# A change to a kernel

A Trainium2 kernel in Tile. Each change is traced through the code before it is run; then its result is given, and at the end why.

## The inputs

From the reference program:

~~~python
kernel_name = 'mk_adj_resnorm_d2_adj_512_36f99a'
def setup_inputs(seed: int = 0):
    np.random.seed(seed)
    _w = jnp.asarray
    def _rec_inputs():
        import jax
        import jax.numpy as jnp
        _gk = jax.random.key(seed)
        x = -0.0005207 + 1.001 * jax.random.normal(jax.random.fold_in(_gk, 1), (4096, 512), jnp.float32)
        _a = jax.random.bernoulli(jax.random.fold_in(_gk, 2), 0.000976562, (4096, 4096))
        adj = _a.astype(jnp.int32)
        return x, adj
    x, adj = _rec_inputs()
    def _L0_gnn_setup():
        import jax, jax.numpy as jnp
        import numpy as np
        N = 4096
        F_IN = 512
        F_OUT = 64
        HEADS = 8
        ALPHA = 0.2
        NEG_INF = -9000000000000000.0
        key = jax.random.key(seed)
        k1, k2, k3, k4 = jax.random.split(key, 4)
        x = jax.random.normal(k1, (N, F_IN), dtype=jnp.float32)
        adj = jax.random.randint(k2, (N, N), 0, 2, dtype=jnp.int32)
        limW = 1.414 * float(np.sqrt(6.0 / (F_IN + F_OUT)))
        lima = 1.414 * float(np.sqrt(6.0 / (2 * F_OUT + 1)))
        W = jax.random.uniform(k3, (HEADS, F_IN, F_OUT), minval=-limW, maxval=limW, dtype=jnp.float32)
        a = jax.random.uniform(k4, (HEADS, 2 * F_OUT), minval=-lima, maxval=lima, dtype=jnp.float32)
        return {'x': x, 'adj': adj, 'W': W, 'a': a}
    _L0_gnn_all = _L0_gnn_setup()
    _L0_gnn_in = {k: v for k, v in _L0_gnn_all.items() if k in ('W', 'a', )}
    del _L0_gnn_all
    def _L1_gnn_setup():
        import jax, jax.numpy as jnp
        import numpy as np
        N, D_IN, D_OUT = (8192, 512, 512)
        key = jax.random.key(seed)
        ks = jax.random.split(key, 8)
        scale_in = 1.0 / np.sqrt(D_IN)
        scale_cat = 1.0 / np.sqrt(2 * D_OUT)
        return {'x': jax.random.normal(ks[0], (N, D_IN), dtype=jnp.float32), 'adj': jax.random.randint(ks[1], (N, N), 0, 2, dtype=jnp.int32), 'W_self': jax.random.uniform(ks[2], (D_IN, D_OUT), jnp.float32, -scale_in, scale_in), 'b_self': jax.random.uniform(ks[3], (D_OUT,), jnp.float32, -scale_in, scale_in), 'W_nb': jax.random.uniform(ks[4], (D_IN, D_OUT), jnp.float32, -scale_in, scale_in), 'b_nb': jax.random.uniform(ks[5], (D_OUT,), jnp.float32, -scale_in, scale_in), 'W_comb': jax.random.uniform(ks[6], (2 * D_OUT, D_OUT), jnp.float32, -scale_cat, scale_cat), 'b_comb': jax.random.uniform(ks[7], (D_OUT,), jnp.float32, -scale_cat, scale_cat)}
    _L1_gnn_all = _L1_gnn_setup()
    _L1_gnn_in = {k: v for k, v in _L1_gnn_all.items() if k in ('W_self', 'b_self', 'W_nb', 'b_nb', 'W_comb', 'b_comb', )}
    del _L1_gnn_all
    return {
        "x": x,
        "adj": adj,
        "L0_gnn_W": _L0_gnn_in["W"],
        "L0_gnn_a": _L0_gnn_in["a"],
        "L1_gnn_W_self": _L1_gnn_in["W_self"],
        "L1_gnn_b_self": _L1_gnn_in["b_self"],
        "L1_gnn_W_nb": _L1_gnn_in["W_nb"],
        "L1_gnn_b_nb": _L1_gnn_in["b_nb"],
        "L1_gnn_W_comb": _L1_gnn_in["W_comb"],
        "L1_gnn_b_comb": _L1_gnn_in["b_comb"],
    }
~~~

## The kernel

This version passes the check below. Parts that the changes do not touch are left out, as marked.

~~~python
from contextlib import ExitStack
from itertools import chain
import concourse.bass as bass
import concourse.tile as tile
from concourse import mybir
from concourse.bass import ts
from concourse.masks import make_identity
from concourse._compat import with_exitstack
F32 = mybir.dt.float32
BF16 = mybir.dt.bfloat16
I8 = mybir.dt.int8
I32 = mybir.dt.int32
AF = mybir.ActivationFunctionType
OP = mybir.AluOpType
AX = mybir.AxisListType
PSUM = bass.MemoryType.PSUM
P = 128
# ... lines 18 to 32 left out
G = 4
# ... lines 34 to 36 left out
def kernel_body(
# ... lines 38 to 43 left out
    w_self: bass.AP,
    b_self: bass.AP,
    w_nb: bass.AP,
# ... lines 47 to 50 left out
):
    nc = tc.nc
    flag_pool = ctx.enter_context(tc.tile_pool(name="flag", bufs=1))
    flag = flag_pool.tile([1, 1], I32, name="flag")
    listed_layers(tc, flag, x, adj, w0, a0, w_self, b_self, w_nb, b_nb, w_comb, b_comb, out)
    fl = nc.values_load(flag[0:1, 0:1])
    with tc.If(fl > 0):
        dense_layers(tc, x, adj, w0, a0, w_self, b_self, w_nb, b_nb, w_comb, b_comb, out)
@with_exitstack
def listed_layers(
# ... lines 61 to 67 left out
    w_self: bass.AP,
    b_self: bass.AP,
    w_nb: bass.AP,
# ... lines 71 to 74 left out
):
    nc = tc.nc
    N, FIN = x.shape
    H, _, D = w0.shape
    NB = N // P
    FB = FIN // P
    HD = H * D
    HH = HD // 2
    FW = H + HD + H
    HW = FW // 2
    TW = H + HD
    SEG = 8
    SC = N // SEG
    RG = P // SEG
    NG = P // RG
    NH = 2
# ... lines 91 to 98 stand in the diff
    xt = tc.dram_tile([N, FIN], F32, name="xt")
    const = ctx.enter_context(tc.tile_pool(name="const", bufs=1))
    ps = ctx.enter_context(tc.tile_pool(name="ps", bufs=1, space=PSUM))
    small = ctx.enter_context(tc.tile_pool(name="small", bufs=3))
    nc.scalar.preload_act_table_set("natural_log_exp_and_others")
    ident = const.tile([P, P], F32, name="ident")
    make_identity(nc, ident)
    triu = const.tile([P, P], BF16, name="triu")
    nc.gpsimd.memset(triu, 1.0)
    nc.gpsimd.affine_select(
        out=triu, in_=triu, compare_op=OP.is_gt, fill=0.0, base=0, pattern=[[1, P]],
        channel_multiplier=-1,
    )
    iota = const.tile([P, KH * P + 1], F32, name="iota")
    nc.gpsimd.iota(
# ... lines 114 to 123 left out
    nc.vector.tensor_scalar(
        scale, scale, float(SHIFT // SC), float(1 << 23), OP.add, OP.mult
# ... lines 126 to 140 left out
    tmp_cm = tc.tile_pool(name="tmp", bufs=1)
    tmp = tmp_cm.__enter__()
# ... lines 143 to 153 left out
    nc.vector.tensor_scalar(isnt, pidx[0:2, 0:1], -1.0, 1.0, OP.mult, OP.add)
    nc.vector.tensor_scalar(c_hi, c_hi, isnt, None, OP.mult)
    nc.vector.scalar_tensor_tensor(
        cols[0:2, :], c_lo, pidx[0:2, 0:1], c_hi, OP.mult, OP.add
# ... lines 158 to 167 left out
    inv_n = const.tile([P, 1], F32, name="inv_n")
    nc.scalar.mul(inv_n, onec, 1.0 / N)
    xs = const.tile([P, NB, FIN], F32, name="xs")
    fmax = const.tile([P, NB, 1], F32, name="fmax")
    lst = const.tile([P, NB, KL + 2 + 1 + H], F32, name="lst")
    nc.vector.tensor_scalar(
        lst[:, :, KL + 2 : KL + 3], pidx[:, 0:1].unsqueeze(1).to_broadcast([P, NB, 1]), 1.0,
        None, OP.add,
# ... lines 176 to 184 left out
        lim, [[P, NE]], base=LE * P + 2, channel_multiplier=0,
        allow_small_or_imprecise_dtypes=True,
    )
    nc.vector.tensor_scalar(lim, lim, float(LX * P + 2), None, OP.min)
    idxe = const.tile([P, NE, KS], U32, name="idxe")
    idxl = const.tile([P, NE], U32, name="idxl")
    esl = const.tile([P, NE, 2], F32, name="esl")
    endl = const.tile([P, NE], F32, name="endl")
    m1 = const.tile([P, FB, HD], F32, name="m1")
    brow = const.tile([P, HD], F32, name="brow")
    tmp_cm.__exit__(None, None, None)
    def pads(wp):
        pad = wp.tile([P, FW], F32, name="row", bufs=2)
        nc.vector.memset(pad[0:1, 0:H], -BIG)
        nc.vector.memset(pad[0:1, H:FW], 0.0)
# ... lines 200 to 210 stand in the diff
    def load_bias():
        brw = small.tile([2 * FB, P], F32, name="brw", bufs=1)
        for k in range(2):
            nc.scalar.dma_start(
                brw[k * FB : (k + 1) * FB, :], (b_self, b_nb)[k].rearrange("(c p) -> c p", p=P)
# ... lines 216 to 246 stand in the diff
            nxt = turned(wr, c + 1, place(c + 1)) if c + 1 < FB else None
            mp = ps.tile([P, HD], F32, name="tp", bufs=1)
            for d in range(FB):
                nc.tensor.matmul(
# ... lines 251 to 257 stand in the diff
        bt = ps.tile([P, 2 * FB], F32, name="sm", bufs=2)
        nc.tensor.transpose(bt, brw, ident[0 : 2 * FB, 0 : 2 * FB])
        bcol = small.tile([P, 2 * FB], F32, name="bcol", bufs=1)
        nc.scalar.copy(bcol, bt)
        return bcol
    def fold_bias(loaded, bcol):
        for d in range(FB):
            nc.vector.scalar_tensor_tensor(
                brow, loaded[1][:, d, :], bcol[:, d : d + 1], brow, OP.mult, OP.add
            )
            yield
    def sum_bias():
        bp = ps.tile([P, HD], F32, name="sm", bufs=2)
        nc.tensor.matmul(bp, lhsT=ones, rhs=brow, start=True, stop=True)
        nc.scalar.copy(brow, bp)
# ... lines 273 to 287 stand in the diff
        for c in range(FB):
            nc.tensor.matmul(
                pw, lhsT=xT[:, c, :], rhs=w_sb[:, c, k * HW : (k + 1) * HW],
                start=(c == 0), stop=(c == FB - 1),
            )
        nc.vector.tensor_copy(row[:, k * HW : (k + 1) * HW], pw)
    def node_rest(b, row):
        nc.vector.tensor_copy(lst[:, b, KL + 3 :], row[:, TW:FW])
        nc.vector.tensor_reduce(
            fmax[:, b, 0:1], row[:, 0:H], AX.X, OP.max, apply_absolute_value=True
        )
# ... lines 299 to 312 stand in the diff
        for k in range(2):
            pq = ps.tile([1, HW], F32, name="sm", bufs=2)
            for c in range(FB):
                nc.tensor.matmul(
                    pq, lhsT=xm[:, c : c + 1], rhs=w_sb[:, c, k * HW : (k + 1) * HW],
                    start=(c == 0), stop=(c == FB - 1),
                )
            nc.vector.tensor_copy(
                mr[0:1, k * HH : (k + 1) * HH], pq[:, (1 - k) * H : (1 - k) * H + HH]
            )
            if k == 0:
                nc.vector.tensor_copy(mf, pq[:, 0:H])
                yield
        nc.gpsimd.dma_start(t0[1:2, 0:H], mf)
        nc.gpsimd.dma_start(t0[1:2, H:TW], mr[0:1, 0:HD])
        yield
# ... lines 329 to 336 left out
    def mask_adj(b, h):
        ab = masks[b, h] = bp.tile([P, NG // NH, SC], BF16, name="ab", bufs=3)
        nc.scalar.activation(
            ab, loads.pop((b, h)), AF.Relu, accum_out=asum[:, b, h : h + 1]
        )
    def key_bank(b):
        key = keys[b] = ps.tile(
            [P, SC], F32, name=("key", "nm")[b % 2], bufs=(1, 2)[b % 2]
        )
        if b not in FIRST:
            nc.scalar.copy(key, colf)
    def fold_adj(b, dp):
        key = keys[b]
        ab = [masks.pop((b, h)) for h in range(NH)]
        for k in range(0 if b in FIRST else 1, 3):
            for t in range(P // 32):
                nc.tensor.matmul(
                    key[ts(t, 32), :],
# ... lines 355 to 359 left out
        if b % G == 0:
            kks[b // G] = dp.tile([P, G, 3, NC], F32, name="kk", bufs=2)
    def max_keys(b):
        kk = kks[b // G][:, b % G, 0, :]
        key = keys.pop(b)
        for q in range(4):
            nc.vector.max(kk[:, q * 8 : (q + 1) * 8], key[:, ts(q, P)])
    def decode(b0, dp, place):
        bs = slice(b0, b0 + G)
        kk = kks.pop(b0 // G)
        for k in range(2):
            top = dp.tile([P, G, NC], I32, name="top", bufs=1)
# ... lines 372 to 375 left out
        yield
        kf = kk.rearrange("p g a c -> p (g a c)")
        ki = dp.tile([P, G * 3 * NC], I32, name="ki", bufs=1)
        nc.vector.tensor_copy(ki, kf)
        nc.vector.tensor_scalar(ki, ki, SC - 1, None, OP.bitwise_and)
        yield
        ke = dp.tile([P, G * 3 * NC], I32, name="ke", bufs=1)
        nc.vector.tensor_scalar(ke, kf.bitcast(I32), 23, None, OP.logical_shift_right)
        kj = dp.tile([P, G, 3 * NC], F32, name="kj", bufs=1)
        nc.vector.scalar_tensor_tensor(
            kj.rearrange("p g c -> p (g c)"), ke, float(SC), ki, OP.mult, OP.add
        )
        yield
        nb = dp.tile([P, G, KL], F32, name="nb", bufs=1)
        for g in range(G):
# ... lines 391 to 393 left out
            yield
        va = dp.tile([P, G, KL], F32, name="va", bufs=1)
        nc.vector.tensor_scalar(va, nb, float(SHIFT), None, OP.is_ge)
        nc.vector.tensor_reduce(deg[:, bs], va, AX.X, OP.add)
        L = lst[:, bs, :]
        nc.vector.scalar_tensor_tensor(
            L[:, :, 0:KL], nb, float(2 - SHIFT), va, OP.add, OP.mult
        )
        nc.vector.tensor_scalar(L[:, :, 0:1], L[:, :, 0:1], 1.0, None, OP.max)
        nc.vector.tensor_scalar(idx[:, bs, 0:K0], L[:, :, 0:K0], float(N + 1), None, OP.min)
        nx = dp.tile([P, G], BF16, name="nx", bufs=1)
        nc.vector.tensor_scalar(nx, deg[:, bs], float(K0), 0.0, OP.subtract, OP.max)
        dg = dp.tile([P, G], F32, name="dg", bufs=1)
        nc.vector.tensor_scalar(dg, deg[:, bs], 1.0, None, OP.max)
        nc.vector.reciprocal(L[:, :, KL + 1], dg)
        for k in range(3):
            yield
        po = ps.tile([P, G], F32, name="sm", bufs=2)
# ... lines 412 to 414 left out
        sts = []
        for b in range(b0, b0 + G):
            io, off, en = iota[:, 0 : KH * P], lst[:, b, KL : KL + 1], end[:, b : b + 1]
            lt = dp.tile([P, KH * P], F32, name="lt", bufs=1)
            st = place(b)
            nc.vector.tensor_scalar(lt, io, en, None, OP.is_lt)
            nc.vector.scalar_tensor_tensor(st, io, off, lt, OP.is_ge, OP.mult)
            sts.append(st)
            yield
        pe = ps.tile([P, G, KH, EX + H], F32, name="sm", bufs=2)
        for g in range(G):
            for k in range(KH):
                nc.tensor.matmul(
                    pe[:, g, k, :], lhsT=sts[g][:, ts(k, P)], rhs=lst[:, b0 + g, K0:],
# ... lines 429 to 438 stand in the diff
        nc.vector.tensor_tensor(
            kx, pidx.unsqueeze(1).to_broadcast([P, G, KH]), es[:, bs, :, KX], OP.subtract
        )
        jk = dp.tile([P, G * KH, KX], F32, name="jk", bufs=1)
        nc.vector.tensor_tensor(
            jk, iota[:, 0:KX].unsqueeze(1).to_broadcast([P, G * KH, KX]),
            kx.rearrange("p g k -> p (g k)").unsqueeze(2).to_broadcast([P, G * KH, KX]),
            OP.is_equal,
        )
        nc.vector.tensor_mul(
            jk, jk, es[:, bs].rearrange("p g k c -> p (g k) c")[:, :, 0:KX]
        )
        jx = dp.tile([P, G, KH], F32, name="jx", bufs=1)
        nc.vector.tensor_reduce(jx.rearrange("p g k -> p (g k)"), jk, AX.X, OP.add)
        nc.vector.tensor_scalar(idx[:, bs, K0:KS], jx, float(N + 1), None, OP.min)
        yield
        nc.vector.tensor_tensor(
            own[:, bs].rearrange("p g k c -> p (g k) c"),
            iota[:, 1 : P + 1].unsqueeze(1).to_broadcast([P, G * KH, P]),
            es[:, bs].rearrange("p g k c -> p (g k) c")[:, :, KX + 2 : KX + 3].to_broadcast(
                [P, G * KH, P]
# ... lines 460 to 462 left out
        yield
    def late_lists(dp, place):
# ... lines 465 to 469 left out
        nc.vector.tensor_reduce(nl, lv, AX.X, OP.add)
# ... lines 471 to 476 left out
        nc.vector.tensor_tensor(idxe, ie, ic, OP.mult)
        tl = dp.tile([P, NE, KL + 3], F32, name="tl", bufs=1)
        nc.vector.tensor_copy(tl, lst[:, 0:NE, 0 : KL + 3])
        yield
        po = ps.tile([P, NE], F32, name="sm", bufs=2)
# ... lines 482 to 484 left out
        for b in range(NE):
            lt = dp.tile([P, KH * P], F32, name="lt", bufs=1)
            nc.vector.tensor_scalar(lt[:, 0:P], iota[:, 0:P], endl[:, b : b + 1], None, OP.is_lt)
            nc.vector.scalar_tensor_tensor(
                place[:, b, :], iota[:, 0:P], tl[:, b, KL : KL + 1], lt[:, 0:P], OP.is_ge, OP.mult
            )
            if b % 2:
                yield
        pe = ps.tile([P, NE, KL + 3], F32, name="sm", bufs=2)
        for b in range(NE):
            nc.tensor.matmul(pe[:, b, :], lhsT=place[:, b, :], rhs=tl[:, b, :], start=True, stop=True)
# ... lines 496 to 508 left out
        nc.vector.tensor_reduce(jx, lv, AX.X, OP.add)
        nc.vector.tensor_scalar(idxl, jx, float(N + 1), None, OP.min)
        yield
    def owners(b, pool):
        s = pool.tile([P, KH, P], F32, name="own", bufs=4)
        for k in range(KH):
            E = es[:, b, k, :]
            nc.vector.tensor_scalar(
                s[:, k, :], iota[:, 1 : P + 1], E[:, KX + 2 : KX + 3],
                E[:, KX + 1 : KX + 2], OP.is_equal, OP.mult,
# ... lines 519 to 525 left out
    def gather_buffer(k):
        pool = ctx.enter_context(tc.tile_pool(name=f"gat{k}", bufs=1))
        return pool.tile([P, KS, TW], F32, name="g")
    def gather(table, b, g, at=None):
        for k in range(KS):
            rows_of(
                g[:, k, 0 : table.shape[1]], table, (idx if at is None else at)[:, b, k : k + 1]
# ... lines 533 to 538 left out
    G0, OWN, ST, E, DN, PR, Y, NM, MV, RS = ({} for _ in range(10))
    def a_owners(b, wp):
        OWN[b] = wp.tile([P, KH, P], F32, name="own", bufs=4)
        nc.scalar.copy(
            OWN[b].rearrange("p k c -> p (k c)"), own[:, b].rearrange("p k c -> p (k c)")
        )
    def a_owned(b, wp):
        ST[b] = wp.tile([P, KH, P], F32, name="st", bufs=2)
        nc.scalar.copy(ST[b].rearrange("p k c -> p (k c)"), of[:, b, :])
    def a_weights(b, wp):
# ... lines 549 to 551 left out
        nc.vector.scalar_tensor_tensor(e, e, SLOPE, e, OP.mult, OP.max)
    def a_exp(b):
        nc.scalar.activation(E[b], E[b], AF.Exp)
    def a_shared_sum(b):
        DN[b] = ps.tile([P, H], F32, name="sm", bufs=2)
# ... lines 557 to 561 left out
    def a_sum(b, wp):
        pd = DN[b]
        dn = DN[b] = wp.tile([P, H], F32, name="dn", bufs=2)
        nc.vector.tensor_reduce(
            dn, E[b][:, 0:K0, :].rearrange("p k h -> p h k"), AX.X, OP.add
# ... lines 567 to 569 left out
    def a_reach(b):
        PR[b] = ps.tile([P, KH, H], F32, name="sm", bufs=2)
# ... lines 572 to 575 left out
    def a_normed(b):
        e = E[b]
        w = E[b] = ps.tile([P, KS, H], F32, name="key", bufs=1)
        nc.vector.tensor_tensor(
            w[:, 0:K0, :], e[:, 0:K0, :], DN[b].unsqueeze(1).to_broadcast([P, K0, H]), OP.mult
        )
        nc.vector.tensor_mul(w[:, K0:KS, :], e[:, K0:KS, :], PR[b])
    def a_weigh(b, sl, to=None):
        gv = G0[b][:, sl, H:TW].rearrange("p k (h d) -> p k h d", h=H)
        nc.vector.tensor_tensor(
            gv if to is None else to.rearrange("p (k h d) -> p k h d", k=1, h=H), gv,
            E[b][:, sl].unsqueeze(3).to_broadcast([P, sl.stop - sl.start, H, D]), OP.mult,
        )
    def a_x(b):
        NM[b] = ps.tile([P, HD], F32, name="nm", bufs=2)
        nc.scalar.copy(NM[b], xs[:, b, :])
# ... lines 592 to 597 left out
    def a_adds(b, wp):
        yp = ps.tile([P, HD], F32, name="pw", bufs=2)
# ... lines 600 to 602 left out
        Y[b] = wp.tile([P, HD], F32, name="y", bufs=2)
        nc.vector.tensor_add(Y[b], yp, G0[b][:, 2, H:TW])
    def a_moments(b):
        mu = MV[b] = small.tile([P, 1], F32, name="ln_sum")
        nc.vector.scalar_tensor_tensor(
            Y[b], Y[b], 1.0, NM[b], OP.mult, OP.add, accum_out=mu
        )
    def root(b, wide):
        rs = RS[b] = small.tile([P, 1], F32, name="ln_rs")
        nc.scalar.activation(
            wide, Y[b], AF.Square, bias=MV[b], scale=-float(HD), accum_out=rs
        )
        nc.scalar.activation(rs, rs, AF.Ln, bias=eps, scale=1.0 / HD**3)
        nc.scalar.activation(rs, rs, AF.Exp, scale=-0.5)
        nc.scalar.mul(MV[b], MV[b], -1.0 / HD)
        nc.scalar.mul(MV[b], MV[b], rs)
    def norm(b, to):
        nc.scalar.activation(to, Y[b], AF.Identity, bias=MV[b], scale=RS[b])
    def a_z(b, xT, m2, wp):
        pz = ps.tile([P, HD], F32, name="pw", bufs=2)
        for c in range(FB):
            nc.tensor.matmul(
                pz, lhsT=xT[:, c, :], rhs=m2[:, c, :], start=(c == 0), stop=(c == FB - 1)
            )
        z = wp.tile([P, HD + 2 * H], F32, name="row", bufs=2)
        nc.scalar.copy(z[:, 0:HD], pz)
        nc.sync.dma_start(t1[2 + b * P : 2 + (b + 1) * P, :], z[:, 0:HD])
    def store_xT(b, xT):
        nc.sync.dma_start(xt[ts(b, P), :], xT.rearrange("p c r -> p (c r)"))
    def g_first(b, g):
        Y[b] = ps.tile([P, HD], F32, name="sm", bufs=2)
        nc.scalar.copy(Y[b], g[:, 0, 0:HD])
    def g_adds(b, g, wp):
        yp = Y[b]
        nc.vector.tensor_add(yp, yp, g[:, 1, 0:HD])
        Y[b] = wp.tile([P, HD], F32, name="y", bufs=2)
        nc.vector.tensor_add(Y[b], yp, g[:, 2, 0:HD])
    def g_bias(b):
        NM[b] = ps.tile([P, HD], F32, name="pw" if b % 2 else "nm", bufs=2)
        nc.scalar.copy(NM[b], brow)
    def load_xT(b, wp):
        xT = wp.tile([P, FB, P], F32, name="xT", bufs=2)
        nc.sync.dma_start(xT.rearrange("p c r -> p (c r)"), xt[ts(b, P), :])
        return xT
    def g_self(b, xT, m1):
        for c in range(FB):
            nc.tensor.matmul(
                NM[b], lhsT=xT[:, c, :], rhs=m1[:, c, :], start=False, stop=(c == FB - 1),
                skip_group_check=True,
            )
    def g_shared(b, g):
        for k in range(KH):
            nc.tensor.matmul(
                NM[b], lhsT=OWN[b][:, k, :], rhs=g[:, K0 + k, 0:HD],
                start=False, stop=(k == KH - 1), skip_group_check=True,
            )
    def g_late(b, gl, wq):
        ol = wq.tile([P, P], F32, name="ol", bufs=2)
        nc.vector.tensor_scalar(
            ol, iota[:, 1 : P + 1], esl[:, b, 1:2], esl[:, b, 0:1], OP.is_equal, OP.mult
# ... lines 663 to 666 left out
    def g_moments(b):
        yp = ps.tile([P, HD], F32, name="sm", bufs=2)
        nc.vector.scalar_tensor_tensor(
            yp, Y[b], lst[:, b, KL + 1 : KL + 2], NM[b], OP.mult, OP.add
        )
        mu = MV[b] = small.tile([P, 1], F32, name="ln_sum")
        nc.vector.scalar_tensor_tensor(
            Y[b], yp, 0.0, xs[:, b, :], OP.max, OP.add, accum_out=mu
        )
    def g_norm(b, wp):
        yo = wp.tile([P, HD + 2 * H], F32, name="row", bufs=2)
        root(b, yo[:, 0:HD])
        norm(b, yo[:, 0:HD])
        nc.sync.dma_start(out[ts(b, P), :], yo[:, 0:HD])
    ctx.enter_context(tc.manual_schedule())
    def some(todo):
# ... lines 683 to 690 stand in the diff
    own = oo.tile([P, NB, KH, P], U8, name="own8")
    dp_cm = tc.tile_pool(name="decode", bufs=1, side="right")
    dp = dp_cm.__enter__()
    bp_cm = tc.tile_pool(name="lists", bufs=1, side="right")
    bp = bp_cm.__enter__()
    colf = bp.tile([P, SC], F32, name="colf")
    nc.gpsimd.iota(
        colf, [[1, SC]], base=0, channel_multiplier=0, allow_small_or_imprecise_dtypes=True
    )
    ap_cm = tc.tile_pool(name="adj", bufs=1, side="right")
    ap = ap_cm.__enter__()
    xa_cm = tc.tile_pool(name="xa", bufs=1)
    xa = xa_cm.__enter__()
    w_sb = xa.tile([P, FB, FW], F32, name="w_sb")
    av = xs[:, NB - 8 : NB - 4, :]
    prs = xs[:, NB - 4 : NB, :]
    nc.scalar.dma_start(
        av[0:1, 0:2].rearrange("p k (h d) -> p k h d", h=H),
        a0.rearrange("h (k d) -> k h d", k=2).unsqueeze(0),
    )
    for h in range(H):
        nc.sync.dma_start(
            w_sb[:, :, H + h * D : H + (h + 1) * D], w0[h].rearrange("(c p) o -> p c o", p=P)
# ... lines 714 to 720 stand in the diff
    load_x(3)
    load_adj(1, ap)
    for b in range(4, XL):
# ... lines 724 to 737 stand in the diff
            by[:, a * HH : (a + 1) * HH].unsqueeze(1).to_broadcast([P, FB, HH]), OP.mult,
        )
    def summed(a, k, pr):
        f = k * TW + a * (H // 2)
        nc.vector.tensor_reduce(
            w_sb[:, :, f : f + H // 2], pr.rearrange("p c (h d) -> p c h d", d=D),
            AX.X, OP.add,
        )
    halves = [t.rearrange("p a (b c) -> p (a b) c", b=2) for t in (prs, av)]
    pr2, pr1 = halves[0][:, 0:FB], (halves[0][:, FB:], halves[1][:, FB:])
    for a in range(2):
        times(nc.gpsimd, a, pr1[a], av[:, 0])
    times(nc.vector, 0, pr2, pa[1])
    summed(0, 0, pr2)
    times(nc.vector, 1, pr2, pa[1])
# ... lines 753 to 767 stand in the diff
        if between is not None:
            fold_adj(between, dp)
            max_keys(between)
        node_half(w, 1, xT, w_sb, row)
        node_rest(w, row)
        store(w, row, nc.gpsimd)
        return row
    def on_own(b):
# ... lines 776 to 782 stand in the diff
    last = {}
    def store(w, row, eng=nc.scalar):
        eng.dma_start(t0[2 + w * P : 2 + (w + 1) * P, :], row[:, 0:TW])
    w, lists = 0, []
# ... lines 787 to 800 stand in the diff
                    mask_adj(b + 1, h)
            node_block(w, xT, None if k else b)
# ... lines 803 to 819 stand in the diff
    load_adj(LB + 1, ap)
# ... lines 821 to 827 stand in the diff
    xa_cm.__exit__(None, None, None)
    gps = [gather_buffer(0)]
    G0[0] = gather(t0, 0, gps[0])
    mask_adj(LB, 1)
    key_bank(LB + 1)
    fold_adj(LB, dp)
    max_keys(LB)
    for h in range(NH):
        mask_adj(LB + 1, h)
    for k in range(4):
        some(lists)
    fold_adj(LB + 1, dp)
    max_keys(LB + 1)
    ap_cm.__exit__(None, None, None)
    gps.append(gather_buffer(1))
    G0[1] = gather(t0, 1, gps[1])
# ... lines 844 to 853 stand in the diff
        some(lists)
    for k in range(12):
        next(m2s)
    lists = [decode(NB - G, dp, on_last)]
    for k in range(8):
        some(lists)
    def on(b):
        return 0 <= b < NB
    XT, G1 = {}, {}
    biased = fold_bias(loaded, bcol[:, FB:])
    for i in range(-2, NB + 1):
        if on(i):
            a_moments(i)
        if on(i - 1 + GA):
# ... lines 868 to 873 left out
        if i == -1:
            for k in range(2):
                next(m2s)
# ... lines 877 to 884 left out
        if on(i):
            root(i, xs[:, i, :])
        if on(i + 2):
            a_exp(i + 2)
        if on(i):
            norm(i, xs[:, i, :])
        if on(i - 1):
            a_z(i - 1, XT.pop(i - 1), m2, wp)
# ... lines 893 to 896 left out
            store_xT(i, XT[i])
        if on(i + 2):
            a_shared_sum(i + 2)
            a_sum(i + 2, wq)
        if i == -2:
            for k in range(2):
                next(m2s)
        if on(i + 1):
            a_shared(i + 1)
        if on(i + 3):
            a_owners(i + 3, wp)
        for k in range({1: 4, 2: 2, 3: 1, 4: 1, 5: 1, 6: 1}.get(i, 0)):
            some(lists)
        if i in (-1, 0):
# ... lines 911 to 916 stand in the diff
    fp_cm.__exit__(None, None, None)
    gps = [gps[(NB + b) % GA] for b in range(GA)]
    gps += [gather_buffer(k) for k in range(GA, GB)]
    gl = ctx.enter_context(tc.tile_pool(name="late", bufs=1)).tile([P, NE, HD], F32, name="gl")
    for b in range(GA, NE):
        G1[b] = gather_early(b, gps[b])
    for b in range(NE):
        gather_late(b, gl)
    for b in range(NE, GB):
        G1[b] = gather(t1, b, gps[b])
    xT = load_xT(0, wp)
    for b in range(2):
        OWN[b] = owners(b, wp)
    for b in range(2):
        g_bias(b)
        g_first(b, G1[b])
# ... lines 933 to 938 stand in the diff
        xT = nxt
    for b in range(2):
        g_late(b, gl, wq)
    g_bias(2)
    for b in range(2):
        OWN[b + 2] = owners(b + 2, wp)
    bad = small.tile([P, 4, NB], F32, name="bad", bufs=1)
    bsum = small.tile([P, 4], F32, name="bsum", bufs=1)
    nc.vector.tensor_reduce(
        bad[:, 0, :], lst[:, :, KL + 3 :], AX.X, OP.max, apply_absolute_value=True
    )
    nc.vector.tensor_scalar(bad[:, 0, :], bad[:, 0, :], FMAX, None, OP.is_gt)
    nc.vector.tensor_scalar(bad[:, 1, :], fmax[:, :, 0], FMAX, None, OP.is_gt)
    nc.vector.tensor_scalar(bad[:, 2, :], end, float(KH * P), None, OP.is_gt)
    nc.vector.memset(bad[:, 3, :], 0.0)
    nc.vector.tensor_scalar(bad[:, 3, 0:NE], endl, float(P), None, OP.is_gt)
    nc.vector.tensor_reduce(bsum[:, 0:1], bad.rearrange("p a b -> p (a b)"), AX.X, OP.add)
    nc.vector.tensor_reduce(bsum[:, 2:3], asum.rearrange("p a b -> p (a b)"), AX.X, OP.add)
    nc.vector.tensor_reduce(bsum[:, 3:4], deg, AX.X, OP.add)
    nc.vector.tensor_sub(bsum[:, 1:2], bsum[:, 2:3], bsum[:, 3:4])
    for b in range(NB):
# ... lines 960 to 964 left out
        if b + 2 < NB:
            nxt = load_xT(b + 3, wp) if b + 3 < NB else None
            g_self(b + 2, xT, m1)
            xT = nxt
        if b + 3 < NB:
            g_bias(b + 3)
        if b > 0:
            g_norm(b - 1, wp)
        if b > 1:
            g_adds(b, G1[b], wq)
            if b + GB < NB:
                G1[b + GB] = gather(t1, b + GB, gps[b % GB])
            if b + 2 < NB:
                OWN[b + 2] = owners(b + 2, wp)
        g_moments(b)
        if b == 4:
            pf = ps.tile([1, 2], F32, name="sm", bufs=2)
            nc.tensor.matmul(pf, lhsT=onec, rhs=bsum[:, 0:2], start=True, stop=True)
            fl = small.tile([1, 2], F32, name="fl", bufs=1)
# ... lines 984 to 989 stand in the diff
    tc: tile.TileContext,
    x: bass.AP,
    adj: bass.AP,
    w0: bass.AP,
    a0: bass.AP,
    w_self: bass.AP,
    b_self: bass.AP,
    w_nb: bass.AP,
    b_nb: bass.AP,
    w_comb: bass.AP,
    b_comb: bass.AP,
    out: bass.AP,
):
    nc = tc.nc
    N, FIN = x.shape
    H, _, D = w0.shape
    NB = N // P
    FB = FIN // P
    JC = 1024
    NJ = N // JC
    JB = JC // P
    IG = 512
    NG = N // IG
    IB = IG // P
    D1 = D + 1
    HH = H // 2
    maskT_d = [
        [tc.dram_tile([P, JB, IG], I8, name=f"maskT_{c}_{g}") for g in range(NG)] for c in range(NJ)
# ... lines 1018 to 1021 left out
    const = ctx.enter_context(tc.tile_pool(name="const", bufs=1))
# ... lines 1023 to 1039 left out
    def layer_norm(y, dst, small):
# ... lines 1041 to 1048 left out
        for k in range(IB):
            nc.vector.tensor_scalar(
                dst[:, k, :], y[:, k, :], mv[:, k, 0:1], rs[:, k : k + 1], OP.subtract, OP.mult
            )
    with tc.tile_pool(name="wh", bufs=1) as whp:
        wh = whp.tile([P, NB, H, D1], F32, name="wh")
        nc.vector.memset(wh[:, :, :, D : D + 1], 1.0)
        with (
            tc.tile_pool(name="p0c", bufs=1) as p0c,
            tc.tile_pool(name="p0", bufs=3) as p0,
            tc.tile_pool(name="p0ps", bufs=2, space=PSUM) as ps,
            tc.tile_pool(name="p0cs", bufs=1, space=PSUM) as ps1,
        ):
            w_sb = p0c.tile([P, FB, H, D], F32, name="w_sb")
            for h in range(H):
                nc.scalar.dma_start(w_sb[:, :, h, :], w0[h].rearrange("(c p) o -> p c o", p=P))
# ... lines 1065 to 1067 left out
            for b in range(NB):
                xb = p0.tile([P, FIN], F32, name="xb")
                nc.sync.dma_start(xb, x[ts(b, P), :])
                tp = ps.tile([P, FB, P], F32, name="tp")
                for c in range(FB):
                    nc.tensor.transpose(tp[:, c, :], xb[:, ts(c, P)], ident)
                xT = p0.tile([P, FB, P], F32, name="xT")
                nc.scalar.copy(xT, tp)
                pw = ps.tile([P, H, D], F32, name="pw")
                for c in range(FB):
                    nc.tensor.matmul(
                        pw, lhsT=xT[:, c, :], rhs=w_sb[:, c], start=(c == 0), stop=(c == FB - 1)
                    )
                nc.scalar.copy(wh[:, b, :, 0:D], pw)
                for k, f in ((0, f1), (1, f2)):
                    pr = p0.tile([P, H, D], F32, name="pr")
                    nc.vector.tensor_mul(pr, wh[:, b, :, 0:D], a_sb[:, :, k * D : (k + 1) * D])
                    nc.vector.tensor_reduce(f[:, b, :], pr, AX.X, OP.add)
# ... lines 1086 to 1093 left out
                if b % JB == JB - 1:
                    j = b // JB
                    fr = p0.tile([H, JC], F32, name="fr")
                    for g in range(JC // 512):
                        tf = ps.tile([H, 512], F32, name="tf")
                        for k in range(4):
                            nc.tensor.transpose(
                                tf[:, ts(k, P)], f2[:, j * JB + g * 4 + k, :], ident
                            )
                        nc.scalar.copy(fr[:, ts(g, 512)], tf)
                    nc.scalar.dma_start(f2_d[j], fr)
            for k in range(2):
                nc.scalar.copy(csum[:, k * HH : (k + 1) * HH, :], cs[k])
        nc.vector.tensor_scalar(f2_08, f2, 1.0 - SLOPE, None, OP.mult)
        nc.vector.tensor_scalar(f2_02, f2, SLOPE, None, OP.mult)
        with (
            tc.tile_pool(name="p1c", bufs=1) as p1c,
            tc.tile_pool(name="p1b", bufs=2) as p1b,
            tc.tile_pool(name="p1", bufs=3) as p1,
            tc.tile_pool(name="p1ps", bufs=4, space=PSUM) as ps,
            tc.tile_pool(name="p1pt", bufs=2, space=PSUM) as pst,
        ):
            fm = p1c.tile([P, NB, H, NJ], F32, name="fm")
            dgc = p1c.tile([P, NB, NJ], F32, name="dgc")
            for c in range(NJ):
                f2b = p1b.tile([P, H, JC], F32, name="f2b")
                nc.scalar.dma_start(f2b, f2_d[c].partition_broadcast(P))
                for g in range(NG):
                    stage = p1b.tile([P, JB, IG], I8, name="stage")
                    for k in range(IB):
                        b = g * IB + k
                        at = p1.tile([P, JC], I32, name="at", bufs=4)
                        nc.sync.dma_start(at, adj[ts(b, P), ts(c, JC)])
# ... lines 1127 to 1131 left out
                        nc.scalar.activation(
                            jk, mk, AF.Identity, accum_out=dgc[:, b, c : c + 1]
                        )
                        tp = ps.tile([P, JB, P], BF16, name="tpm")
                        for q in range(JB):
                            nc.tensor.transpose(tp[:, q, :], mk[:, ts(q, P)], identb)
                        nc.scalar.activation(
                            stage[:, :, ts(k, P)], tp, AF.Identity, bias=neg1, scale=2.0
                        )
                        for h in range(H):
                            jv = p1.tile([P, JC], BF16, name="jv", bufs=2)
                            nc.vector.tensor_tensor_reduce(
                                jv, ng, f2b[:, h, :], 1.0, -3e38, OP.add, OP.max,
# ... lines 1145 to 1149 left out
            nc.vector.tensor_reduce(dg, dgc, AX.X, OP.add)
# ... lines 1151 to 1156 left out
            nc.scalar.copy(zs, tz)
            nc.sync.dma_start(dg_d, zs)
            mx = p1c.tile([P, NB, H], F32, name="mx")
            nc.vector.tensor_reduce(mx, fm, AX.X, OP.max)
            nc.vector.tensor_add(mx, mx, f1)
            nc.vector.scalar_tensor_tensor(mx, mx, SLOPE, mx, OP.mult, OP.max)
            ab = p1c.tile([P, NB, 2, H], F32, name="ab")
            nc.vector.tensor_sub(ab[:, :, 0, :], f1, mx)
            nc.vector.scalar_tensor_tensor(ab[:, :, 1, :], f1, SLOPE, mx, OP.mult, OP.subtract)
            for g in range(NG):
                ta = pst.tile([2 * H, IG], F32, name="tab")
                for k in range(IB):
                    nc.tensor.transpose(
                        ta[:, ts(k, P)],
# ... lines 1171 to 1174 left out
                nc.scalar.copy(sa, ta)
                nc.scalar.dma_start(ab_d[g], sa)
        x1p = ctx.enter_context(tc.tile_pool(name="x1", bufs=1, side="right"))
        x1 = x1p.tile([P, NB, FIN], F32, name="x1")
        with (
            tc.tile_pool(name="p2m", bufs=6) as pm,
            tc.tile_pool(name="p2b", bufs=2) as pb,
            tc.tile_pool(name="p2e", bufs=5) as pe,
            tc.tile_pool(name="p2s", bufs=2) as sm,
            tc.tile_pool(name="p2ps", bufs=3, space=PSUM) as ps,
            tc.tile_pool(name="p2pt", bufs=2, space=PSUM) as pst,
        ):
            for g in range(NG):
                mt = []
                for c in range(NJ):
                    m = pm.tile([P, JB, IG], I8, name="mt")
# ... lines 1191 to 1198 left out
                for h in range(H):
# ... lines 1200 to 1204 left out
                    acc = ps.tile([D1, IG], F32, name="acc")
                    for j in range(NB):
                        e = pe.tile([P, IG], F32, name="e")
                        nc.vector.scalar_tensor_tensor(
                            e, abb[:, 0, :], f2_08[:, j, h : h + 1], abb[:, 1, :], OP.add, OP.max
                        )
                        nc.vector.scalar_tensor_tensor(
                            e, mt[j // JB][:, j % JB, :], BIG, e, OP.mult, OP.min
# ... lines 1213 to 1216 left out
                    oT = sm.tile([D1, IG], F32, name="oT")
                    nc.scalar.copy(oT, acc)
                    to = pst.tile([P, IB, P], F32, name="to")
                    for k in range(IB):
                        nc.tensor.transpose(to[:, k, 0:D1], oT[:, ts(k, P)], ident[:D1, :D1])
                    rd = sm.tile([P, IB, 1], F32, name="rd")
                    nc.vector.reciprocal(rd, to[:, :, D : D + 1])
                    nc.vector.tensor_tensor(
# ... lines 1225 to 1227 left out
                        OP.mult,
                    )
                for k in range(IB):
                    xr = sm.tile([P, FIN], F32, name="xr")
                    nc.sync.dma_start(xr, x[ts(g * IB + k, P), :])
                    nc.vector.tensor_add(xg[:, k, :], xg[:, k, :], xr)
                layer_norm(xg, xg, sm)
    with (
        tc.tile_pool(name="p3w", bufs=1) as pw,
        tc.tile_pool(name="p3m", bufs=2) as pm,
        tc.tile_pool(name="p3", bufs=2) as p3,
        tc.tile_pool(name="p3a", bufs=1, space=PSUM) as psa,
        tc.tile_pool(name="p3ps", bufs=2, space=PSUM) as ps,
    ):
        ws = pw.tile([P, FB, FIN], F32, name="ws")
        nc.scalar.dma_start(ws, w_self.rearrange("(c p) o -> p c o", p=P))
        wn = pw.tile([P, FB, FIN], F32, name="wn")
        nc.scalar.dma_start(wn, w_nb.rearrange("(c p) o -> p c o", p=P))
        wc = pw.tile([P, 2 * FB, FIN], F32, name="wc")
        nc.scalar.dma_start(wc, w_comb.rearrange("(c p) o -> p c o", p=P))
        bc = pw.tile([P, FIN], F32, name="bc")
# ... lines 1249 to 1252 left out
        tb = ps.tile([P, 2 * FB], F32, name="mm")
# ... lines 1254 to 1256 left out
        for g in range(NG):
# ... lines 1258 to 1265 left out
            for c in range(NJ):
                mu = pm.tile([P, JB, IG], I8, name="mu")
                nc.sync.dma_start(mu, maskT_d[c][g])
                mf = pm.tile([P, JB, IG], F32, name="mf")
                nc.vector.tensor_scalar(mf[:, 0 : JB // 2], mu[:, 0 : JB // 2], 0.0, None, OP.max)
                nc.scalar.activation(mf[:, JB // 2 :], mu[:, JB // 2 :], AF.Relu)
                for q in range(JB):
                    j = c * JB + q
                    for f in range(FB):
                        nc.tensor.matmul(
                            acc[f],
                            lhsT=x1[:, j, ts(f, P)],
# ... lines 1278 to 1284 left out
            xT = p3.tile([P, FB, IG], F32, name="x1T", bufs=1)
            for f in range(FB):
                tp = ps.tile([P, IB, P], F32, name="mm")
                for k in range(IB):
                    nc.tensor.transpose(tp[:, k, :], x1[:, g * IB + k, ts(f, P)], ident)
                nc.scalar.copy(xT[:, f, :], tp)
            cb = p3.tile([P, 2 * FB, IG], F32, name="cb", bufs=1)
            for s, (w, src) in enumerate(((ws, xT), (wn, agT))):
                for d in range(FB):
                    pc = ps.tile([P, IG], F32, name="mm")
                    for f in range(FB):
                        nc.tensor.matmul(
                            pc,
                            lhsT=w[:, f, ts(d, P)],
# ... lines 1299 to 1304 left out
            y = p3.tile([P, IB, FIN], F32, name="y")
            for k in range(IB):
                po = ps.tile([P, FIN], F32, name="po")
                for q in range(2 * FB):
                    nc.tensor.matmul(
                        po,
                        lhsT=cb[:, q, ts(k, P)],
                        rhs=wc[:, q, :],
# ... lines 1313 to 1316 left out
                nc.vector.scalar_tensor_tensor(
                    y[:, k, :], y[:, k, :], 0.0, x1[:, g * IB + k, :], OP.max, OP.add
                )
            layer_norm(y, y, p3)
            nc.sync.dma_start(out[ts(g, IG), :].rearrange("(k p) d -> p k d", p=P), y)
# ... lines 1322 to 1354 left out
~~~

## The check

Each version is built for the chip and then run in the instruction-level simulator with its race detector on. The run must end, and the outputs must be finite and agree with the reference within bounds. A version can fail by a data race, a semaphore race, a deadlock, NaN or inf, wrong values, a read of memory that it has not written, or a refusal by the build. The simulator fills memory that was never written with NaN and refuses most reads of bytes that still belong to an earlier tile. Tile gives a tile its slot at its first write; tiles of one tag take their slots in the order in which the code first writes them, while other ready work may be reordered; a deadlock over slots is found when the kernel is built.

## Change 1, to the kernel above

~~~diff
--- before.py
+++ after.py
@@ -91,8 +91,9 @@
     XL = 8
     NC = 32
     EX = KX + 2 + 1
-    AHEAD = (14, 19)
+    AHEAD = (3, 7)
     FIRST = (0, 1, 3)
+    EARLY = NB - 3
     LB = NB - 2
     t0 = tc.dram_tile([N + 2, TW], F32, name="t0")
     t1 = tc.dram_tile([N + 2, HD], F32, name="t1")
@@ -200,11 +201,9 @@
         nc.scalar.dma_start(t0[0:1, :], pad[0:1, 0:TW])
         nc.scalar.dma_start(t1[0:1, :], pad[0:1, H:TW])
         nc.scalar.dma_start(t1[1:2, :], pad[0:1, H:TW])
-    def load_fold(k, w, fp, eng):
-        wr = fp.tile([P, FB, HD], F32, name="wr")
-        eng.dma_start(wr, w.rearrange("(c p) o -> p c o", p=P))
-        wc = fp.tile([P, FB, HD], F32, name="wc")
-        eng.dma_start(
+    def load_fold(k, w, wr, wc):
+        nc.sync.dma_start(wr, w.rearrange("(c p) o -> p c o", p=P))
+        nc.sync.dma_start(
             wc, w_comb[k * HD : (k + 1) * HD, :].rearrange("(c p) o -> p c o", p=P)
         )
         return wr, wc
@@ -216,31 +215,12 @@
             )
         return brw
     def turned(wr, c, wT):
-        tp = ps.tile([P, FB, P], F32, name="sm", bufs=2)
+        tp = ps.tile([P, FB, P], F32, name="key", bufs=1)
         for d in range(FB):
             nc.tensor.transpose(tp[:, d, :], wr[:, c, ts(d, P)], ident)
         nc.scalar.copy(wT, tp.rearrange("p c r -> p (c r)"))
         return wT.rearrange("p (c r) -> p c r", c=FB)
-    def fold_halves(loaded, m, place):
-        wr, wc = loaded
-        wT = turned(wr, 0, place(0))
-        yield
-        for c in range(FB):
-            for k in range(2):
-                mp = ps.tile([P, HD], F32, name="nm", bufs=2)
-                for d in range(2 * k, 2 * k + 2):
-                    nc.tensor.matmul(
-                        mp, lhsT=wT[:, d, :], rhs=wc[:, d, :], start=(d == 2 * k),
-                        stop=(d == 2 * k + 1),
-                    )
-                if k == 0:
-                    nc.scalar.copy(m[:, c, :], mp)
-                else:
-                    nc.vector.tensor_add(m[:, c, :], m[:, c, :], mp)
-                    if c + 1 < FB:
-                        wT = turned(wr, c + 1, place(c + 1))
-                yield
-    def fold_quarters(loaded, m, place):
+    def fold_weights(loaded, place):
         wr, wc = loaded
         wT = turned(wr, 0, place(0))
         for c in range(FB):
@@ -251,7 +231,7 @@
                     mp, lhsT=wT[:, d, :], rhs=wc[:, d, :], start=(d == 0), stop=(d == FB - 1)
                 )
                 if d == FB - 1:
-                    nc.scalar.copy(m[:, c, :], mp)
+                    nc.scalar.copy(wr[:, c, :], mp)
                 yield
             wT = nxt
     def bias_columns(brw):
@@ -273,15 +253,21 @@
     def load_x(b, eng=nc.sync):
         if b < NB:
             eng.dma_start(xs[:, b, :], x[ts(b, P), :])
-    def sum_x(b, xacc):
-        if b < NB:
-            nc.gpsimd.tensor_tensor(xacc, xacc, xs[:, b, :], OP.add)
-    def transposed(b, wp, tag="tp"):
-        tp = ps.tile([P, FB, P], F32, name=tag, bufs=1)
+    def transposed(b, wp, sums=None, only=False):
+        tp = ps.tile([P, FB, P], F32, name="tp", bufs=1)
         for c in range(FB):
             nc.tensor.transpose(tp[:, c, :], xs[:, b, ts(c, P)], ident)
-        t = wp.tile([P, FB, P], F32, name="xT", bufs=2)
-        nc.scalar.copy(t, tp)
+        if only:
+            t = tp
+        else:
+            t = wp.tile([P, FB, P], F32, name="xT", bufs=2)
+        if sums is None or b >= EARLY and not only:
+            nc.scalar.copy(t, tp)
+        else:
+            for c in range(FB):
+                nc.scalar.activation(
+                    t[:, c, :], tp[:, c, :], AF.Copy, accum_out=sums[:, c, b : b + 1]
+                )
         return t
     def node_half(b, k, xT, w_sb, row):
         pw = ps.tile([P, HW], F32, name="pw", bufs=2)
@@ -299,14 +285,10 @@
         nc.gpsimd.tensor_copy(
             f1s[:, b, 0:K0, :], lst[:, b, KL + 3 :].unsqueeze(1).to_broadcast([P, K0, H])
         )
-    def mean_row(w_sb, xacc, wp):
-        pm = ps.tile([P, FB], F32, name="sm", bufs=2)
-        for c in range(FB):
-            nc.tensor.matmul(
-                pm[:, c : c + 1], lhsT=xacc[:, ts(c, P)], rhs=inv_n, start=True, stop=True
-            )
+    def mean_row(w_sb, sums, wp):
         xm = small.tile([P, FB], F32, name="xm", bufs=1)
-        nc.vector.tensor_copy(xm, pm)
+        nc.vector.tensor_reduce(xm, sums, AX.X, OP.add)
+        nc.vector.tensor_scalar(xm, xm, 1.0 / N, None, OP.mult)
         yield
         mr = wp.tile([P, FW], F32, name="row", bufs=2)
         mf = small.tile([1, H], F32, name="mf", bufs=1)
@@ -429,10 +411,7 @@
                     start=True, stop=True,
                 )
         for g in range(G):
-            if b0 + 2 * G < LB:
-                nc.gpsimd.tensor_copy(of[:, b0 + g, :], sts[g])
-            else:
-                nc.scalar.copy(of[:, b0 + g, :], sts[g])
+            nc.scalar.copy(of[:, b0 + g, :], sts[g])
         nc.vector.tensor_copy(es[:, bs], pe[:, :, :, 0:EX])
         nc.vector.tensor_copy(f1s[:, bs, K0:KS, :], pe[:, :, :, EX:])
         kx = dp.tile([P, G, KH], F32, name="kx", bufs=1)
@@ -683,8 +662,12 @@
         for p in todo:
             next(p, None)
     wp = ctx.enter_context(tc.tile_pool(name="work", bufs=1))
+    fc_cm = tc.tile_pool(name="foldc", bufs=1, side="right")
+    fc = fc_cm.__enter__()
     fp_cm = tc.tile_pool(name="fold", bufs=1, side="right")
     fp = fp_cm.__enter__()
+    def weight(pool, name):
+        return pool.tile([P, FB, HD], F32, name=name)
     oo_cm = tc.tile_pool(name="owners", bufs=1, side="right")
     oo = oo_cm.__enter__()
     of = oo.tile([P, NB, KH * P], U8, name="of")
@@ -714,7 +697,6 @@
         )
     load_x(0, nc.scalar)
     brw = load_bias()
-    loaded = load_fold(0, w_self, fp, nc.sync)
     load_x(1)
     load_adj(0, ap)
     load_x(2)
@@ -724,14 +706,13 @@
         load_x(b)
     nc.vector.memset(brow, 0.0)
     nc.scalar.dma_start(brow[0:1, :], b_comb.rearrange("(a o) -> a o", a=1))
-    xacc = xa.tile([P, FIN], F32, name="xacc")
-    nc.gpsimd.memset(xacc, 0.0)
+    sums = xa.tile([P, FB, NB], F32, name="sums")
     pa = []
     for k in range(2):
         pa.append(ps.tile([P, HD], F32, name=("sm", "key")[k], bufs=(2, 1)[k]))
         nc.tensor.matmul(pa[k], lhsT=ones[0:1, :], rhs=av[0:1, k], start=True, stop=True)
     nc.scalar.copy(av[:, 0], pa[0])
-    xT = transposed(0, wp)
+    xT = transposed(0, wp, sums)
     def times(eng, a, pr, by):
         eng.tensor_tensor(
             pr, w_sb[:, :, H + a * HH : H + (a + 1) * HH],
@@ -753,15 +734,10 @@
     summed(1, 0, pr2)
     summed(0, 1, pr1[0])
     summed(1, 1, pr1[1])
-    m1s = fold_halves(loaded, m1, lambda c: xs[:, (NB - 12, NB - 11, NB - 4, NB - 3)[c], :])
-    next(m1s)
     key_bank(0)
     for h in range(NH):
         mask_adj(0, h)
     bcol = bias_columns(brw)
-    biased = fold_bias(loaded, bcol[:, 0:FB])
-    for b in range(XL // 2):
-        sum_x(b, xacc)
     def node_block(w, xT, between=None):
         row = wp.tile([P, FW], F32, name="row", bufs=2)
         node_half(w, 0, xT, w_sb, row)
@@ -776,7 +752,7 @@
         return wp.tile([P, KH * P], F32, name="own", bufs=4)
     def on_last(b):
         if b % G == 0:
-            last[0] = fp.tile([P, FB, HD], F32, name="wc").rearrange(
+            last[0] = weight(fc, "wc").rearrange(
                 "p c (k r) -> p (c k) r", k=2
             )
         return last[0][:, b % G, :]
@@ -787,14 +763,13 @@
     for b in range(LB - 1):
         for k in range(1 + (b in AHEAD)):
             load_x(w + k + XL)
-            sum_x(w + k + XL // 2, xacc)
         load_adj(b + 2, ap)
         if b == 4:
             pads(wp)
         for k in range(2):
             some(lists)
         for k in range(1 + (b in AHEAD)):
-            nxt = transposed(w + 1, wp)
+            nxt = transposed(w + 1, wp, sums)
             if k == 0:
                 key_bank(b + 1)
                 for h in range(NH):
@@ -803,17 +778,15 @@
             w, xT = w + 1, nxt
         for k in range(2):
             some(lists)
-        if b == 0 or b % 2:
-            next(m1s, None)
-        if 1 <= b <= 4:
-            next(biased)
         if b == 16:
             lates = late_lists(dp, fp.tile([P, FB * HD // P, P], F32, name="wr"))
         if b >= 16:
             next(lates, None)
-        if b == 25:
-            pieces = mean_row(w_sb, xacc, wp)
-        if b >= 25:
+        if b in (23, 24, 25):
+            transposed(EARLY + b - 23, wp, sums, True)
+        if b == 26:
+            pieces = mean_row(w_sb, sums, wp)
+        if b >= 26:
             next(pieces, None)
         if b % G == G - 1:
             lists = [decode(b + 1 - G, dp, on_own)]
@@ -821,7 +794,8 @@
     node_block(w, xT)
     key_bank(LB)
     mask_adj(LB, 0)
-    loaded = load_fold(1, w_nb, fp, nc.sync)
+    m2 = weight(fp, "wr")
+    loaded = load_fold(1, w_nb, m2, weight(fc, "wc"))
     fold_adj(LB - 1, dp)
     max_keys(LB - 1)
     some(lists)
@@ -844,10 +818,9 @@
     bp_cm.__exit__(None, None, None)
     wq = ctx.enter_context(tc.tile_pool(name="work2", bufs=1))
     gps += [gather_buffer(k) for k in range(2, GA)]
-    m2 = loaded[0]
-    m2s = fold_quarters(
-        loaded, m2, lambda c: wp.tile([P, FW], F32, name="row", bufs=2)[:, 0:FIN]
-    )
+    def place(c):
+        return wp.tile([P, FW], F32, name="row", bufs=2)[:, 0:FIN]
+    m2s = fold_weights(loaded, place)
     a_owners(0, wp)
     a_owned(0, wq)
     for k in range(7):
@@ -911,6 +884,12 @@
             for k in range(2):
                 next(biased)
         if i == 7:
+            loaded = load_fold(0, w_self, m1, weight(fc, "wc"))
+        if 16 <= i < 20:
+            if i == 16:
+                biased = fold_bias(loaded, bcol[:, 0:FB])
+            next(biased)
+        if i == 20:
             sum_bias()
     dp_cm.__exit__(None, None, None)
     oo_cm.__exit__(None, None, None)
@@ -933,6 +912,8 @@
         g_shared(b, G1[b])
         g_adds(b, G1[b], wq)
         G1[b + GB] = gather(t1, b + GB, gps[b])
+    for _ in fold_weights(loaded, place):
+        pass
     for b in range(2):
         nxt = load_xT(b + 1, wp)
         g_self(b, xT, m1)
@@ -984,6 +965,7 @@
             nc.vector.tensor_scalar(fl, pf, 0.0, None, OP.not_equal)
             nc.vector.tensor_add(flag, fl[:, 0:1], fl[:, 1:2])
     g_norm(NB - 1, wp)
+    fc_cm.__exit__(None, None, None)
 @with_exitstack
 def dense_layers(
     ctx: ExitStack,
~~~

### Trace

1. Hunks in order.
   - Constants: `AHEAD = (3, 7)`, `EARLY = NB - 3` (29; N=4096, P=128, NB=32).
   - `load_fold`: takes destination tiles and issues on sync.
   - `turned`: PSUM tag "sm" becomes "key". `fold_halves` goes; `fold_quarters` becomes `fold_weights`, writing into `wr`.
   - `sum_x` goes. `transposed` gains `sums` and `only`. `mean_row` reduces `sums`.
   - `of` copies all go to ScalarE.
   - New right-side pool `fc` holds "wc"; `fp` keeps "wr".
   - The first w_self load, `xacc`, `m1s` and the early bias fold go.
   - Loop: the early `only` transposes at b=23..25, `mean_row` from b=26.
   - m2 is loaded into `fp`/`fc`. w_self is loaded into `m1` at i=7, bias folded at i=16..19, `sum_bias` at i=20, `m1` folded before the first `g_self`, `fc` closed at the end.

2. AHEAD. Does w run past its loads? At b=0, w=0 loads block 8. At b=3, w=3 loads 11 and 12 and transposes 4 and 5; then w=5 at b=4, loading 13. From b=8, w=b+2; w=23 at b=21 loads block 31. At b=28, w=30 transposes 31, leaving w=31 for the final `node_block(w, xT)`. Two extras before and after, so the count holds.

3. Is every column of `sums` written before the reduce? Block 0 comes from `transposed(0, wp, sums)`. The transpose at iteration b reaches b+3 from b=8, so 28 is reached at b=25. Blocks 29, 30, 31 come from `transposed(EARLY + b - 23, wp, sums, True)` at b=23, 24, 25, and all were loaded by b=21. At b=26..28 the ordinary transposes of 29..31 take the plain copy through `b >= EARLY and not only`. All 32 columns precede b=26.

4. Does the mean stay the same? `tp[p, c, r]` is x at row r, feature c*128+p, so its accumulator summed over blocks gives feature c*128+p, which matches `lhsT=xm[:, c : c + 1]`. `tensor_reduce` takes [P,4,32] to [P,4], then 1/N scales it. The `only` form reads and writes fp32 PSUM in place on ScalarE; the Trainium skill allows ScalarE 4-byte PSUM writes and an accumulator output with PSUM operands. Copy is in every table set.

5. Does `mean_row` finish with fewer calls? It yields after xm, inside k=0, and after the DMAs: three. Calls fall at b=26, 27, 28. The third writes `t0[1:2, ...]`. `mr` takes a "row" slot at b=27; the single row of b=28 uses the other, and the row of block 31 follows `mr`'s DMAs. No cycle over the two slots.

6. PSUM written-bits, tag "key". Each transpose in `turned` may clear the bank's bits, leaving only some columns marked. The Trainium skill says VectorE and ScalarE writes never set them, so an accumulation onto `nc.scalar.copy(key, colf)` afterwards would overwrite the seed. Is there one? Even `key_bank` blocks end at LB=30, whose `max_keys(LB)` precedes `m2s = fold_weights(loaded, place)`. Later users of "key" are `a_normed`, written by VectorE, and the m1 fold. Neither adds a matmul to a seeded tile there. The order clears it.

7. Tag "nm" has lost the full-bank `start` matmuls of `fold_halves`. Who marks its two slots now? `FIRST = (0, 1, 3)`: blocks 1 and 3 run k=0 through TensorE over all four 32-partition strips, the first two "nm" tiles. If slots alternate, each bank is marked before block 5's seed. Slot choice is the builder's and the flag lines of `fold_adj` are left out; FIRST names exactly the first two odd blocks, so the intent fits. No later partial write in "nm" is visible.

8. m2. `m2` is both `wr` and result. With c=0, `turned(wr, 0)` and `turned(wr, 1)` are drawn first; the copy then overwrites `wr[:, 0, :]`, already consumed. For c=1, `turned(wr, 2)` needs the row slot of wT0, whose last matmul came at the fourth next. Calls: 12+2+2=16, equal to 4*4 yields.

9. "wc" in `fc`, one slot, three tiles.
   - First: w_nb's half, read by m2s until i=-1 and by `next(biased)` twice at i=-1 and i=0.
   - Second: `on_last`. Decode has ten yields before its first place; eight calls precede the loop and i=1 gives four, so the first write is at i=1, after those reads. Its last reads come in the fifteenth call, at i=3.
   - Third: `load_fold(0, w_self, m1, weight(fc, "wc"))` at i=7. Each release precedes the next first write.

10. Bias. `brow` starts with b_comb in row 0, gains the nb part at i=-1, 0 and the self part at i=16..19 (four nexts, four yields), then `sum_bias` at i=20 sums partitions. `g_bias` comes after the loop. `bcol[:, 0:FB]` is the self half by `(b_self, b_nb)[k]`. Generator arguments are bound at creation, so rebinding `loaded` is harmless.

11. m1. Nothing writes `m1` before i=7 and no printed line reads it. The late fold drains entirely before `g_self(b, xT, m1)`. It uses "key" and "tp" while `g_bias` holds "nm" and "pw"; tags total 1+2+1+2+2=8 banks, as before. "row" tiles from `a_z` have only their stores left to finish.

12. Removed consumers: no printed line still names `xacc`, `m1s`, `sum_x` or `fold_halves`. Lines 893 to 896 are left out and probably transpose; a call without the old `tag` works, but this is unseen.

13. Space. The loop phase keeps wr plus wc, and `sums` takes 512 bytes where `xacc` took 2 KiB. After `fp_cm.__exit__` `fc` still holds 4*512*4 = 8192 bytes beside GB gather buffers and `gl`; GA, GB and NE are left out, so no total can be formed. Pool order on the right begins with fc, fp, oo, dp, so closing `fc` last respects the stack.

14. `of` copies: ScalarE fp32 to U8, already used for later blocks; `sts` slots (own, bufs=4) release after them.

15. Weighing: no printed line yields a fault. The riskiest new access is `turned`'s clearing transposes in the "key" bank, closed by `max_keys(LB)` standing before the first fold. Residual doubts are the 8 KiB held in the last phase and the "nm" slot order. The forecast is a pass.

Verdict before the run: it passes the check (chance of passing: 77 in 100).

### Result

The version passed the check.

## Why change 1 passed

A near version read memory that it had not written, or went out of bounds:

~~~text
RuntimeError: Attempt to read data for sbuf tensor sums_203 (id: 48) accessed memory that's partially uninitialized
~~~

From that version to this one:

~~~diff
--- before.py
+++ after.py
@@ -94,4 +94,5 @@
     AHEAD = (3, 7)
     FIRST = (0, 1, 3)
+    EARLY = NB - 3
     LB = NB - 2
     t0 = tc.dram_tile([N + 2, TW], F32, name="t0")
@@ -253,10 +254,13 @@
         if b < NB:
             eng.dma_start(xs[:, b, :], x[ts(b, P), :])
-    def transposed(b, wp, sums=None):
+    def transposed(b, wp, sums=None, only=False):
         tp = ps.tile([P, FB, P], F32, name="tp", bufs=1)
         for c in range(FB):
             nc.tensor.transpose(tp[:, c, :], xs[:, b, ts(c, P)], ident)
-        t = wp.tile([P, FB, P], F32, name="xT", bufs=2)
-        if sums is None:
+        if only:
+            t = tp
+        else:
+            t = wp.tile([P, FB, P], F32, name="xT", bufs=2)
+        if sums is None or b >= EARLY and not only:
             nc.scalar.copy(t, tp)
         else:
@@ -779,4 +783,6 @@
         if b >= 16:
             next(lates, None)
+        if b in (23, 24, 25):
+            transposed(EARLY + b - 23, wp, sums, True)
         if b == 26:
             pieces = mean_row(w_sb, sums, wp)
@@ -786,5 +792,4 @@
             lists = [decode(b + 1 - G, dp, on_own)]
     load_adj(LB + 1, ap)
-    next(pieces, None)
     node_block(w, xT)
     key_bank(LB)
~~~

`mean_row` most easily breaks at its first `next`, at b = 26, where `nc.vector.tensor_reduce(xm, sums, AX.X, OP.add)` reads all 32 columns of `sums`.

The deciding rule comes from the check and the message: every byte that a `tensor_reduce` reads must have been written. At iteration b ≥ 8 the loop transposes block b + 3, so block 28 is reached at b = 25.

`if b in (23, 24, 25): transposed(EARLY + b - 23, wp, sums, True)` writes columns 29, 30 and 31 before b = 26. Their blocks were loaded by b = 21. The guard `b >= EARLY and not only` sends the later ordinary transposes of those blocks through the plain copy.

The near version lacks that line and the `only` form. Its ordinary transpose at b = 26 adds column 29 just before `mean_row` starts, so columns 30 and 31 are still unwritten. The message names `sums_203` as "partially uninitialized" but not the reader. It is likely the `tensor_reduce`, the only printed reader of `sums`.

The near version's extra `next(pieces, None)` after the loop comes too late to help: the reduce runs in the first call.

On a chip. No chip run of this version is shown, and a pass in the simulator leaves that open.

The trace in hindsight. The forecast was right. Step 3 decided it: it counts columns 29 to 31 as written at b = 23, 24 and 25, ahead of the reduce at b = 26, and the near version's message confirms what that prevents.

Step 14's "`sts` slots (own, bufs=4)" is false for the last group: `on_last` places those in the single "wc" tile, as step 9 says.

Step 7 rests on an assumed slot order and on left-out lines of `fold_adj`, and step 12 guesses at unseen lines. Step 13 could form no total. No step checks that `late_lists` is done with its "wr" tile before `m2 = weight(fp, "wr")`; lines of `late_lists` are left out. The pass settles these doubts for the build and the simulator only.

To carry over. When a running sum is replaced by one accumulator column per block, count which columns exist at the iteration where the reduce first runs, and check that blocks processed later get their column by another path.
